# A change to a kernel

A Trainium2 kernel in raw Bass. Each change is traced through the code before it is run; then its result is given, and at the end why.

## The inputs

The reference program's inputs, by name, type and shape:

~~~text
x: float32 [64, 32, 128]
ctx_1024: float32 [64, 257, 128]
L0_xattn_Wv: float32 [128, 128]
L0_xattn_Wk: float32 [128, 128]
L0_xattn_Wq: float32 [128, 128]
L0_xattn_Wo: float32 [128, 128]
L0_xattn_bo: float32 [128]
L0_attn_W_dkv: float32 [128, 32]
L0_attn_W_uk: float32 [32, 512]
L0_attn_W_uv: float32 [32, 512]
L0_attn_W_dq: float32 [128, 64]
L0_attn_W_uq: float32 [64, 512]
L0_attn_W_qr: float32 [64, 256]
L0_attn_W_kr: float32 [128, 32]
L0_attn_W_out: float32 [512, 128]
L0_attn_idx_wq: float32 [128, 256]
L0_attn_idx_wk: float32 [128, 64]
L0_attn_idx_w: float32 [4]
L0_attn_raw_delta: float32 [16]
L0_ffn_w_router: float32 [8, 128]
L0_ffn_w_gate: float32 [8, 352, 128]
L0_ffn_w_up: float32 [8, 352, 128]
L0_ffn_w_down: float32 [8, 128, 352]
~~~

## The kernel

This version passes the check below. Parts that the changes do not touch are left out, as marked.

~~~python
import concourse.bass as bass
from concourse import mybir
from contextlib import ExitStack
import math
F32 = mybir.dt.float32
F32R = mybir.dt.float32r
ALU = mybir.AluOpType
ACT = mybir.ActivationFunctionType
AX = mybir.AxisListType
# ... lines 10 to 17 stand in the diff
NH, DH, DR = 8, 64, 32
CKV, CQ = 32, 64
E, I = 8, 352
TB = 4
U = E * I // 128
PARTS = 3
STARTS = [n for n in range(U) if n == 0 or 128 * n // I != (128 * n - 128) // I or (128 * n + 127) // I != (128 * n - 1) // I]
Q = len(STARTS)
def run_of(n):
    return max(q for q in range(Q) if STARTS[q] <= n)
# ... lines 28 to 31 left out
def bc(ap, shape):
    return ap.broadcast_to(shape)
def f(ap):
# ... lines 35 to 41 stand in the diff
        def sb(name, shape, dt=F32, stack=held):
            return stack.enter_context(nc.sbuf_tensor(name, shape, dt))
        def sem(name):
            return held.enter_context(nc.semaphore(name))
        X = sb("X", [128, T, D])
        I128 = sb("I128", [128, 128])
# ... lines 48 to 55 left out
        WA = sb("WA", [CQ, NH, 2, 32])
        Wvo = sb("Wvo", [128, 2, D])
        cosT = sb("cosT", [128, 16])
        sinT = sb("sinT", [128, 16])
# ... lines 60 to 66 stand in the diff
        GH, GL = sb("GH", [128, U, 128], F32R), sb("GL", [128, U, 128], F32R)
        UH, UL = sb("UH", [128, U, 128], F32R), sb("UL", [128, U, 128], F32R)
        WH, WL = sb("WH", [128, U, D], F32R), sb("WL", [128, U, D], F32R)
# ... lines 70 to 84 stand in the diff
        OT = sb("OT", [128, 128], F32, first)
        WqS, WkS, WvS, WoS = (sb(n, [128, 128], F32, first) for n in ("WqS", "WkS", "WvS", "WoS"))
        boB = sb("boB", [128, D], F32, first)
        HM = sb("HM", [128, G], F32, first)
        small = sb("small", [128, 6, 16], F32, first)
        cpos, spos = sb("cpos", [128, 16], F32, first), sb("spos", [128, 16], F32, first)
# ... lines 91 to 97 stand in the diff
        xl = sb("xl", [128, 2, 128], F32, second)
        xlT = sb("xlT", [128, 2, 128], F32, second)
        cqT = sb("cqT", [CQ, 2, 128], F32, second)
        RR = sb("RR", [128, 2, 9, 32], F32, second)
        AB = sb("AB", [128, 2, 9, 32], F32, second)
        EX = sb("EX", [128, 2, 9, 32], F32, second)
        LG = sb("LG", [128, 2, 9, 32], F32, second)
        SPL = sb("SPL", [128, 2, 9, 2, 16], F32, second)
        MC = sb("MC", [128, 2, 9, 2, 16], F32, second)
        MS = sb("MS", [128, 2, 9, 2, 16], F32, second)
        TT = sb("TT", [128, 2, 10, 2, 32], F32, second)
        XT = sb("XT", [128, 2, 5, 128], F32, second)
        SS = sb("SS", [128, 2, 8, 32], F32, second)
        SD = sb("SD", [128, 2, 8, 32], F32, second)
        SE = sb("SE", [128, 2, 8, 32], F32, second)
        SN = sb("SN", [128, 2, 8, 32], F32, second)
        PTb = sb("PTb", [128, 2, 8, 32], F32, second)
        CKB = sb("CKB", [128, 2, 4, 32], F32, second)
        nm8 = sb("nm8", [128, 2, 8], F32, second)
# ... lines 117 to 131 stand in the diff
        hH, hL = sb("hH", [128, 6, 512], F32R), sb("hL", [128, 6, 512], F32R)
        YS = sb("YS", [128, 512])
        PS = held.enter_context(nc.psum_tensor("PS", [128, 8, 512], F32))
        bank = [PS[:, i, :] for i in range(8)]
        in_x = [sem(f"in_x{n}") for n in range(4)]
        in_ident, in_sa, in_wqk, in_attn, in_moe, in_rot = (sem("in_" + n) for n in ("ident", "sa", "wqk", "attn", "moe", "rot"))
        in_ctx = [sem(f"in_ctx{j}") for j in range(4)]
        ln_step, std_ready, ln_out = sem("ln_step"), sem("std_ready"), sem("ln_out")
        x1_stats, x2_stats = sem("x1_stats"), sem("x2_stats")
        ln_turned, ln_copied = sem("ln_turned"), sem("ln_copied")
        q_ready, q_scaled = sem("q_ready"), sem("q_scaled")
        pad_set = sem("pad_set")
        x_biased = sem("x_biased")
        rot_step, rot_act = sem("rot_step"), sem("rot_act")
        absorbed, absorbed_out = sem("absorbed"), sem("absorbed_out")
        in_sel = sem("in_sel")
# ... lines 148 to 153 stand in the diff
            sem("o_summed"), sem("wo_done"), sem("x1_ready"))
        b = {n: sem("b_" + n) for n in (
            "xl", "turned", "xlT", "cqT", "kv", "q", "rr", "abs", "exp", "ln", "copied", "sp", "mc", "ms",
            "rot", "dup", "T", "xt_a", "xt_v", "s", "ss", "max", "sub", "se", "sum", "inv", "norm", "pt", "pv",
            "os", "o", "x2", "pe_ready", "kr", "ckv", "blocks")}
        c = {n: sem("c_" + n) for n in (
            "xe", "turned", "xeT", "xeH", "xeL", "logits", "tk", "pair", "comb", "combT", "ct", "cbm", "cb",
# ... lines 161 to 168 stand in the diff
            return 2 * i + s - 1
        LN_STEPS = 8
        def finish_norm(v, n):
            done = [LN_STEPS * n]
            def step(ins):
                ins.then_inc(ln_step, 1)
                done[0] += 1
                return done[0]
            half, dif, dev = lnt[:, 0, :], lnt[:, 1, :], lnt[:, 2, :]
# ... lines 178 to 194 left out
        def _(sp):
            sp.dma_start(small[:, 0, :], bc(raw_delta.unsqueeze(0), [128, 16])).then_inc(in_rot, 16)
            for dst, src in ((cpos, cos_pos), (spos, sin_pos), (BM, own_sequence)):
                sp.dma_start(dst[:, :], src).then_inc(in_rot, 16)
# ... lines 199 to 211 stand in the diff
                sp.dma_start(dst, src).then_inc(in_attn, 16)
# ... lines 213 to 218 stand in the diff
            sp.dma_start(UW[:, :, :], w_up).then_inc(in_moe, 16)
            sp.dma_start(DW[:, :, :], w_down).then_inc(in_moe, 16)
            sp.dma_start(wrT[:, :], w_router).then_inc(in_moe, 16)
            sp.dma_start(rank[:, :], expert_rank).then_inc(in_moe, 16)
            with sp.Fori(2, T) as i:
                for j in range(4):
                    load_ctx(4 * i + j, j)
            sp.wait_ge(x1_stats, 2 * T)
            sp.dma_start(SEL[:, :, :], expert_sel).then_inc(in_sel, 16)
            sp.sem_inc(out_free, 1)
            with sp.Fori(0, TB) as tb:
                sp.wait_ge(c["out"], 4 * tb + 4)
                sp.dma_start(out[bass.ds(tb * 512, 512), :].rearrange("(t p) d -> p t d", p=128), OUT[:, :, :]).then_inc(stored, 16)
                sp.wait_ge(stored, 16 * tb + 16)
# ... lines 233 to 252 stand in the diff
                if counts(k):
                    g.wait_ge(o_summed, k)
                g.tensor_tensor(O2[:, :, :], OM[:, 0:2, :], OM[:, 2:4, :], ALU.add).then_inc(o_halved, 1)
                g.wait_ge(o_halved, k + 1)
                if j == 0 and counts(unit):
# ... lines 258 to 268 stand in the diff
            for j in range(4):
                mask_queries(j, j)
            g.wait_ge(ln_out, T)
            for n in range(4):
# ... lines 273 to 278 stand in the diff
                for j in range(4):
                    step(4 * i + j, j, i)
            for k in range(B - 4, B):
                step(k, k % 4, T - 1, True)
            sum_heads(B - 1, 3, T - 1)
            g.wait_ge(in_sel, 16)
            g.tensor_copy(SELr[:, :, :], SEL[:, :, :]).then_inc(sel_ready, 1)
            def first_stage(i):
                for s in range(2):
# ... lines 288 to 291 left out
                    g.tensor_tensor(CKB[:, s, :, :], bc(TT[:, s, 8, 0, :].unsqueeze(1), [128, 4, 32]),
                                    bc(BM[:, :].unsqueeze(2), [128, 4, 32]), ALU.mult).then_inc(b["blocks"], 1)
                for s in range(2):
                    w = first_of(i, s)
                    g.wait_ge(b["sp"], w)
                    full = [128, 9, 2, 16]
                    g.tensor_tensor(MS[:, s, :, :, :], SPL[:, s, :, :, :], bc(sinT[:, :].unsqueeze(1).unsqueeze(1), full), ALU.mult).then_inc(b["ms"], 1)
# ... lines 299 to 314 left out
            def weighted(tb, n):
                q = run_of(n)
                at = U * tb + n
                g.wait_ge(c["cb"], Q * tb + q + 1)
                g.wait_ge(c["hu"], at + 1)
                if counts(at - 1):
# ... lines 321 to 327 stand in the diff
                for n in range(U):
                    weighted(tb, n)
        @block.scalar
        def _(a):
            a.wait_ge(in_rot, 64)
            a.activation(small[:, 1, :], small[:, 0, :], ACT.Exp, scale=-1.0).then_inc(rot_act, 1)
# ... lines 334 to 336 left out
            a.wait_ge(in_wqk, 96)
            root(a, 0)
            def normed_out(n):
                a.wait_ge(ln_turned, n + 1)
                a.activation(XLT[:, 512 * n:512 * n + 512], bank[n][:, :], ACT.Copy).then_inc(ln_copied, 1)
            def scale_queries(n):
# ... lines 343 to 385 stand in the diff
                for j in range(4):
                    step(4 * i + j, j)
            for k in range(B - 4, B):
                step(k, k % 4, True)
            root(a, 1)
            def normed_turned(i):
                for s in range(2):
                    a.wait_ge(b["turned"], first_of(i, s))
                    a.activation(xlT[:, s, :], bank[s][:, 0:128], ACT.Copy).then_inc(b["xlT"], 1)
            def softmax_exp(i):
                for s in range(2):
                    a.wait_ge(b["sub"], second_of(i, s))
                    a.activation(SE[:, s, :, :], SD[:, s, :, :], ACT.Exp, scale=(DH + DR) ** -0.5).then_inc(b["se"], 1)
            def softplus_exp(i):
                for s in range(2):
# ... lines 401 to 403 left out
                    a.activation(RR[:, s, 0:8, :], q[:, :, 1, :], ACT.Copy).then_inc(b["rr"], 1)
# ... lines 405 to 408 left out
                    a.activation(EX[:, s, :, :], AB[:, s, :, :], ACT.Exp, scale=-1.0).then_inc(b["exp"], 1)
            def softplus_log(i):
                for s in range(2):
                    w = first_of(i, s)
                    a.wait_ge(b["exp"], w)
                    a.activation(LG[:, s, :, :], EX[:, s, :, :], ACT.Ln, bias=1.0).then_inc(b["ln"], 1)
                for s in range(2):
                    q = bank[2 + s][:, :].rearrange("p (h c d) -> p h c d", c=2, d=32)
                    a.activation(TT[:, s, 0:8, 0, :], q[:, :, 0, :], ACT.Copy).then_inc(b["copied"], 1)
# ... lines 418 to 457 left out
            def spread(tb, q):
                a.wait_ge(c["cbm"], Q * tb + q + 1)
# ... lines 460 to 462 left out
                a.activation(CB[:, q % 2, :], bank[7][:, :], ACT.Copy).then_inc(c["cb"], 1)
            def hidden_high(tb, n):
# ... lines 465 to 469 left out
                a.activation(hH[:, slot(o), :], hc[:, o % 2, :], ACT.Copy).then_inc(c["hH"], 1)
            def summed(tb):
                a.wait_ge(c["down"], U * tb)
                a.activation(YS[:, :], bank[6][:, :], ACT.Copy).then_inc(c["ys"], 1)
            def block_of(tb, first=False):
                for n in range(U):
                    if n in STARTS and not (first and n == 0):
                        spread(tb, run_of(n))
                    gated(tb, n)
                    if n == 3 and not first:
                        summed(tb)
# ... lines 481 to 487 stand in the diff
                        hidden_high(tb, n)
            block_of(0, True)
            with a.Fori(1, TB) as tb:
# ... lines 491 to 495 left out
        def _(v):
# ... lines 497 to 499 left out
            v.tensor_scalar(sm(1), sm(1), 1.0, None, ALU.add).then_inc(rot_step, 1)
# ... lines 501 to 503 left out
            v.tensor_scalar(sm(2), sm(2), -math.pi, math.pi / 2, ALU.mult, ALU.add).then_inc(rot_step, 1)
            v.wait_ge(rot_step, 3)
            v.scalar_tensor_tensor(out=sm(4), in0=sm(2), scalar=-1.0, in1=sm(2), op0=ALU.mult, op1=ALU.max).then_inc(rot_step, 1)
            v.wait_ge(rot_step, 4)
            v.tensor_scalar(sm(4), sm(4), -1.0, math.pi / 2, ALU.mult, ALU.add).then_inc(rot_step, 1)
            v.wait_ge(rot_act, 3)
            v.scalar_tensor_tensor(out=sm(1), in0=sm(3), scalar=-2.0, in1=sm(5), op0=ALU.mult, op1=ALU.mult).then_inc(rot_step, 1)
            v.scalar_tensor_tensor(out=sm(2), in0=sm(3), scalar=2.0, in1=sm(3), op0=ALU.mult, op1=ALU.mult).then_inc(rot_step, 1)
# ... lines 512 to 514 left out
            v.tensor_tensor(cosT[:, :], cpos[:, :], sm(2), ALU.mult).then_inc(rot_step, 1)
            v.tensor_tensor(sm(0), spos[:, :], sm(1), ALU.mult).then_inc(rot_step, 1)
            v.tensor_tensor(sinT[:, :], spos[:, :], sm(2), ALU.mult).then_inc(rot_step, 1)
            v.tensor_tensor(sm(3), cpos[:, :], sm(1), ALU.mult).then_inc(rot_step, 1)
            v.wait_ge(rot_step, 12)
            v.tensor_tensor(cosT[:, :], cosT[:, :], sm(0), ALU.subtract).then_inc(rot_step, 1)
            v.tensor_tensor(sinT[:, :], sinT[:, :], sm(3), ALU.add).then_inc(rot_step, 1)
            for t in range(T):
                if t % 4 == 0:
                    v.wait_ge(in_x[t // 4], 16)
                v.bn_stats(ST[:, t, :], X[:, t, :]).then_inc(x1_stats, 1)
            v.wait_ge(x1_stats, T)
            finish_norm(v, 0)
            for t in range(T):
                v.tensor_scalar(XL[:, t, :], X[:, t, :], mean[:, t:t + 1], rstd[:, t:t + 1], ALU.subtract, ALU.mult).then_inc(ln_out, 1)
            def maxima(k):
                if counts(4 * k):
                    v.wait_ge(exped, 4 * k)
# ... lines 533 to 590 stand in the diff
            v.tensor_copy(Wvo[:, :, :].rearrange("p r n -> p (r n)"), bank[6][:, 0:256]).then_inc(absorbed_out, 1)
            v.wait_ge(x_biased, 4)
            for k in range(4):
                step(k, k, 0)
            with v.Fori(1, T - 1) as i:
                for j in range(4):
# ... lines 597 to 603 stand in the diff
            finish_norm(v, 1)
            def normed_tiles(i):
                for s in range(2):
                    t = 2 * i + s
                    v.tensor_scalar(xl[:, s, :], X[:, bass.ds(t, 1), :].rearrange("p t d -> p (t d)"),
                                    mean[:, bass.ds(t, 1)], rstd[:, bass.ds(t, 1)], ALU.subtract, ALU.mult).then_inc(b["xl"], 1)
            def centred_scores(i):
                for s in range(2):
# ... lines 612 to 616 left out
                    v.tensor_reduce(nm8[:, s, :], SS[:, s, :, :], AX.X, ALU.max).then_inc(b["max"], 1)
                    v.wait_ge(b["max"], w)
                    v.tensor_tensor(SD[:, s, :, :], SS[:, s, :, :], bc(nm8[:, s, :].unsqueeze(2), [128, 8, 32]), ALU.subtract).then_inc(b["sub"], 1)
# ... lines 620 to 623 left out
            def keys_and_values(i):
                for s in range(2):
                    v.tensor_copy(RR[:, s, 8, :], bank[s][:, 256 + CKV:256 + CKV + DR]).then_inc(b["kr"], 1)
                    v.tensor_copy(TT[:, s, 8:10, 0, :], bc(bank[s][:, 256:256 + CKV].unsqueeze(1), [128, 2, 32])).then_inc(b["ckv"], 1)
            def probabilities(i):
                for s in range(2):
                    w = second_of(i, s)
                    v.wait_ge(b["se"], w)
                    v.tensor_reduce(s8[:, s, :], SE[:, s, :, :], AX.X, ALU.add).then_inc(b["sum"], 1)
# ... lines 633 to 660 left out
            def residual2(i):
                for s in range(2):
                    v.wait_ge(b["o"], second_of(i, s))
                    xt = X[:, bass.ds(2 * i + s - 2, 1), :].rearrange("p t d -> p (t d)")
                    v.tensor_tensor(xt, bank[6 + s][:, 128:256], xt, ALU.add).then_inc(b["x2"], 1)
                for s in range(2):
                    v.wait_ge(b["x2"], second_of(i, s))
                    xt = X[:, bass.ds(2 * i + s - 2, 1), :].rearrange("p t d -> p (t d)")
# ... lines 669 to 701 left out
                v.tensor_scalar(xe[:, t, :], X[:, t, :], mean[:, t:t + 1], rstd[:, t:t + 1], ALU.subtract, ALU.mult).then_inc(c["xe"], 1)
# ... lines 703 to 754 left out
            def result(tb):
                v.wait_ge(c["yT"], tb)
                v.wait_ge(out_free, tb)
                for n in range(4):
                    v.tensor_tensor(OUT[:, n, :], bank[5][:, 128 * n:128 * n + 128],
                                    X[:, bass.ds(4 * (tb - 1) + n, 1), :].rearrange("p t d -> p (t d)"), ALU.add).then_inc(c["out"], 1)
# ... lines 761 to 774 left out
        def _(t):
            t.wait_ge(in_ident, 16)
            def turn_x(n):
                for m in range(4):
                    t.wait_ge(ln_out, 4 * n + m + 1)
                    ins = t.transpose(bank[n][:, 128 * m:128 * m + 128], XL[:, 4 * n + m, :], I128[:, :])
                ins.then_inc(ln_turned, 1)
# ... lines 782 to 789 stand in the diff
            project_queries(3)
            def absorb():
                t.wait_ge(in_attn, 16 * 6)
                for h in range(NH):
                    ins = t.matmul(bank[5][0:CQ, 32 * h:32 * h + 32], uqT[:, h, :], ukT[:, h, :], start=True, stop=True)
                ins.then_inc(absorbed, 1)
                t.wait_ge(v_copied, 2)
                for h in range(NH):
                    hp, r = h // 2, h % 2
                    ins = t.matmul(bank[6][32 * hp:32 * hp + 32, 128 * r:128 * r + 128], uvT[:, h, :], woutS[:, h, :], start=True, stop=True)
                ins.then_inc(absorbed, 1)
            def project_keys(k, j, unit):
                t.wait_ge(in_ctx[j % 4], 16 * (unit + j // 4) + 16)
                if counts(k):
# ... lines 804 to 817 stand in the diff
                t.wait_ge(k_copied, k + 1)
                if counts(4 * k):
# ... lines 820 to 875 stand in the diff
            t.wait_ge(q_scaled, 4)
            score(0, 0)
            project_keys(2, 2, 0)
# ... lines 879 to 883 left out
            with t.Fori(1, T - 1) as i:
                for j in range(4):
                    step(4 * i + j, j, i)
# ... lines 887 to 892 stand in the diff
            def turn_normed(i):
                for s in range(2):
                    t.wait_ge(b["xl"], first_of(i, s))
                    t.transpose(bank[s][:, 0:128], xl[:, s, :], I128[:, :]).then_inc(b["turned"], 1)
            def latent_scores(i):
                for s in range(2):
# ... lines 899 to 902 left out
                    for j in range(4):
                        for r in range(2):
                            rows, q = slice(64 * r, 64 * r + 64), slice(32 * j, 32 * j + 32)
                            ins = t.matmul(bank[4 + 2 * r + s][32 * j:32 * j + 32, 0:128],
                                           XT[rows, s, 4, q], XT[rows, s, 0:4, q], start=True, stop=True)
                    ins.then_inc(b["s"], 1)
# ... lines 909 to 918 left out
            def weigh_compressed(i):
                for s in range(2):
                    t.wait_ge(b["blocks"], second_of(i, s))
                    t.wait_ge(b["pt"], second_of(i, s))
                    for r in range(2):
                        probs = PTb[:, s, 4 * r:4 * r + 4, :].rearrange("p h q -> p (h q)")
                        ins = t.matmul(bank[4 + s][:, 256 + 128 * r:384 + 128 * r], probs,
                                       CKB[:, s, :, :].rearrange("p j d -> p (j d)"), start=True, stop=True)
                    ins.then_inc(b["pv"], 1)
            def latent_out(i):
                for s in range(2):
                    t.wait_ge(b["os"], second_of(i, s))
                    for r in range(2):
                        ins = t.matmul(bank[6 + s][:, 128:256], OS[:, s, r, :], Wvo[:, r, :], start=(r == 0), stop=(r == 1))
                    ins.then_inc(b["o"], 1)
            def turn_rotated(i):
                for s in range(2):
                    t.wait_ge(b["dup"], first_of(i, s))
                    t.wait_ge(b["copied"], first_of(i, s))
                    for n in range(5):
                        src = TT[:, s, 2 * n:2 * n + 2, :, :].rearrange("p h c d -> p (h c d)")
                        dst = bank[2 + s][:, 128 * n:128 * n + 128] if n < 4 else bank[4 + s][:, 128:256]
                        ins = t.transpose(dst, src, I128[:, :])
# ... lines 942 to 965 left out
            def route(n):
                t.wait_ge(c["xeT"], n + 1)
                for m in range(4 * n, 4 * n + 4):
                    ins = t.matmul(bank[4][:, E * m:E * m + E], xeT[:, 128 * m:128 * m + 128], wrT[:, :], start=True, stop=True)
                ins.then_inc(c["logits"], 1)
            for n in range(4):
                for m in range(4):
                    t.wait_ge(c["xe"], 4 * n + m + 1)
                    ins = t.transpose(bank[n][:, 128 * m:128 * m + 128], xe[:, 4 * n + m, :], I128[:, :])
# ... lines 975 to 982 left out
            def gate_and_up(tb, n):
                at = U * tb + n
                xh, xl_ = xeH[:, bass.ds(512 * tb, 512)], xeL[:, bass.ds(512 * tb, 512)]
                for name, wh, wl, bk in (("gate", GH, GL, n % 2), ("up", UH, UL, 2 + n % 2)):
                    if counts(at - 1):
                        t.wait_ge(c["silu"] if name == "gate" else c["hu"], at - 1)
                    for q, (w_, x_) in enumerate(((wh, xh), (wl, xh), (wh, xl_))):
                        ins = t.matmul(bank[bk][:, :], w_[:, n, :], x_, start=(q == 0), stop=(q == 2))
                    ins.then_inc(c[name], 1)
            def down(tb, n):
# ... lines 993 to 998 left out
                for q, (w_, h_) in enumerate(((WH, hH), (WL, hH), (WH, hL))):
                    ins = t.matmul(bank[6][:, :], w_[:, o, :], h_[:, slot(o), :], start=(o == 0 and q == 0),
                                   stop=(o == U - 1 and q == 2))
                ins.then_inc(c["down"], 1)
            def turn_back(tb):
                t.wait_ge(c["ys"], tb)
                t.wait_ge(out_free, tb)
                for n in range(4):
                    ins = t.transpose(bank[5][:, 128 * n:128 * n + 128], YS[:, 128 * n:128 * n + 128], I128[:, :])
                ins.then_inc(c["yT"], 1)
            def block_of(tb, first=False):
                for n in range(U):
# ... lines 1011 to 1013 left out
                    if first and n == 1:
                        t.wait_ge(c["comb"], 5)
                        t.wait_ge(c["zero"], 1)
                        turn_weights(0)
                        turn_weights(1)
                        t.wait_ge(c["ct"], 1)
                        spread(tb, 0)
                    if first and n == 2:
                        for m in (2, 3):
                            t.wait_ge(c["ct"], m - 1)
                            turn_weights(m)
                    if n >= 3 or not first:
                        down(tb, n)
                    if n == 6 and not first:
# ... lines 1028 to 1034 stand in the diff
            t.wait_ge(c["xeL"], 4)
            block_of(0, True)
            with t.Fori(1, TB) as tb:
                block_of(tb)
# ... lines 1039 to 1041 left out
def kernel(x, ctx_1024, L0_xattn_Wv, L0_xattn_Wk, L0_xattn_Wq, L0_xattn_Wo, L0_xattn_bo, L0_attn_W_dkv, L0_attn_W_uk,
           L0_attn_W_uv, L0_attn_W_dq, L0_attn_W_uq, L0_attn_W_qr, L0_attn_W_kr, L0_attn_W_out, L0_attn_idx_wq,
           L0_attn_idx_wk, L0_attn_idx_w, L0_attn_raw_delta, L0_ffn_w_router, L0_ffn_w_gate, L0_ffn_w_up, L0_ffn_w_down):
    import numpy as np
    import concourse.bacc as bacc
    from concourse.bass_utils import run_bass_kernel_spmd
# ... lines 1048 to 1060 stand in the diff
        "w_kv": np.concatenate([a(L0_attn_W_dkv), a(L0_attn_W_kr)], axis=1),
        "w_uqT": a(L0_attn_W_uq).reshape(CQ, NH, DH).transpose(2, 1, 0),
        "w_ukT": a(L0_attn_W_uk).reshape(CKV, NH, DH).transpose(2, 1, 0),
        "w_uvT": a(L0_attn_W_uv).reshape(CKV, NH, DH).transpose(2, 1, 0),
        "w_qr": a(L0_attn_W_qr).reshape(CQ, NH, DR),
        "w_out": a(L0_attn_W_out).reshape(NH, DH, D).transpose(1, 0, 2),
        "raw_delta": a(L0_attn_raw_delta),
        "w_router": a(L0_ffn_w_router).T,
        "w_gate": a(L0_ffn_w_gate).transpose(2, 0, 1).reshape(D, U, 128),
        "w_up": a(L0_ffn_w_up).transpose(2, 0, 1).reshape(D, U, 128),
        "w_down": a(L0_ffn_w_down).transpose(0, 2, 1).reshape(U, 128, D).transpose(1, 0, 2),
        "ident": np.eye(128, dtype=np.float32),
        "head_mask": ((p[:, None] // XD) % G == np.arange(G)[None, :]).astype(np.float32),
        "cos_pos": np.cos(angle).astype(np.float32),
        "sin_pos": np.sin(angle).astype(np.float32),
        "own_sequence": (p[:, None] // L == np.arange(4)[None, :]).astype(np.float32),
        "expert_rank": np.tile(E - np.arange(E, dtype=np.float32), (128, 1)),
        "expert_sel": chosen,
    }
    arrays = {n: np.ascontiguousarray(v) for n, v in arrays.items()}
# ... lines 1081 to 1086 stand in the diff
~~~

## The check

Each version is built for the chip and then run in the instruction-level simulator with its race detector on. The run must end, and the outputs must be finite and agree with the reference within bounds. A version can fail by a data race, a semaphore race, a deadlock, NaN or inf, wrong values, a read of memory that it has not written, or a refusal by the build. The simulator fills memory that was never written with NaN and refuses most reads of bytes that still belong to an earlier tile. The race detector takes semaphore waits and drains, with what follows from them, as order. Queue order serves between TensorE's matmuls and transposes, except in the row-tile case below; on another engine it does not order a compute instruction's write after an earlier compute instruction's read, whatever the distance. It also counts as data races, when nothing orders them, two engines on one PSUM bank and 32-partition quadrant, reads included; two matmuls from different row tiles of one tiling mode into one bank and quadrant; and two Pool instructions in which different Q7 cores both read or both write the same 16 partitions, the cores being counted from each operand's start partition. A wait on an engine's compute instruction covers its earlier compute instructions. Most reads of SBUF or PSUM bytes last written under another tensor's name are refused, padding included.

## Change 1, to the kernel above

~~~diff
--- before.py
+++ after.py
@@ -10,8 +10,7 @@
 B, L, D = 64, 32, 128
 S = 257
 SP = 258
-SQ = 260
-KC = SP // 3
+KC = 128
 XH, XD = 16, 8
 G = 4
 T = B * L // 128
@@ -35,7 +34,7 @@
     return ap.bitcast(F32)
 def counts(value):
     return not isinstance(value, int) or value > 0
-def build(nc, x, ctxT, wq, wk, wv, wo, bo, w_dq, w_kv, w_uqT, w_ukT, w_uvT, w_qr, w_out, raw_delta,
+def build(nc, x, ctxT, ctx_last, v_last, wq, wk, wv, wo, bo, w_dq, w_kv, w_uqT, w_ukT, w_uvT, w_qr, w_out, raw_delta,
           w_router, w_gate, w_up, w_down, ident, head_mask, cos_pos, sin_pos, own_sequence, expert_rank, expert_sel, out):
     held = ExitStack()
     with held:
@@ -60,7 +59,7 @@
         BM = sb("BM", [128, 4])
         wrT = sb("wrT", [128, E])
         rank = sb("rank", [128, E])
-        SELr = sb("SELr", [32, Q, 128], F32R)
+        SELr = sb("SELr", [128, Q, 128], F32R)
         GW = sb("GW", [128, U, 128])
         UW = sb("UW", [128, U, 128])
         DW = sb("DW", [128, U, D])
@@ -70,15 +69,20 @@
         first = ExitStack()
         XL = sb("XL", [128, T, D], F32, first)
         XLT = sb("XLT", [128, T * 128], F32, first)
-        CR = sb("CR", [128, 4, SP], F32, first)
-        KS = sb("KS", [128, 2, SP], F32, first)
-        V = sb("V", [KC, 4, 3, D], F32, first)
+        CR = sb("CR", [128, 4, S], F32, first)
+        KS = sb("KS", [128, 2, S], F32, first)
+        V = sb("V", [KC, 4, 2, D], F32, first)
         QM = sb("QM", [128, 4, G, L], F32, first)
-        PR = sb("PR", [128, 2, G, SQ], F32, first)
-        PT = sb("PT", [KC, 3, 512], F32, first)
+        PR = sb("PR", [128, 2, G, SP], F32, first)
+        HALF = sb("HALF", [128, 2, SP // 2], F32, first)
+        PT = sb("PT", [KC, 2, 512], F32, first)
+        CL = sb("CL", [128, B], F32, first)
+        VL = sb("VL", [B, D], F32, first)
+        VLB = sb("VLB", [128, B, D], F32, first)
+        PL = sb("PL", [128, 2, G, L], F32, first)
         nmax = sb("nmax", [128, G], F32, first)
         rsum, rinv = sb("rsum", [128, 2, G], F32, first), sb("rinv", [128, G], F32, first)
-        RI = sb("RI", [128, G, L], F32, first)
+        RI = sb("RI", [128, 2, G, L], F32, first)
         RM = sb("RM", [128, G, L], F32, first)
         OM = sb("OM", [128, G, L], F32, first)
         O2 = sb("O2", [128, 2, L], F32, first)
@@ -91,7 +95,7 @@
         uqT = sb("uqT", [DH, NH, CQ], F32, first)
         ukT = sb("ukT", [DH, NH, CKV], F32, first)
         uvT = sb("uvT", [DH, NH, CKV], F32, first)
-        woutS = PT[0:DH, 0:2, :].rearrange("p a n -> p (a n)").rearrange("p (h d) -> p h d", h=NH)
+        woutS = PT[0:DH, :, :].rearrange("p a n -> p (a n)").rearrange("p (h d) -> p h d", h=NH)
         first.close()
         OUT = sb("OUT", [128, 4, D])
         second = ExitStack()
@@ -117,15 +121,15 @@
         s8 = sb("s8", [128, 2, 8], F32, second)
         r8 = sb("r8", [128, 2, 8], F32, second)
         OS = sb("OS", [128, 2, 2, 128], F32, second)
-        SEL = sb("SEL", [32, Q, 128], F32, second)
+        SEL = sb("SEL", [128, Q, 128], F32, second)
         second.close()
         xe = sb("xe", [128, T, 128])
         xeH, xeL = sb("xeH", [128, T * 128], F32R), sb("xeL", [128, T * 128], F32R)
         tk = sb("tk", [128, 10, T, E])
         tm = sb("tm", [128, 8, T])
         cHi = sb("cHi", [128, T, E], F32R)
-        comb = sb("comb", [128, T, 32])
-        CT = sb("CT", [32, T * 128], F32R)
+        comb = xe
+        CT = sb("CT", [128, T * 128], F32R)
         hidden = sb("hidden", [128, 4, 2, 512])
         CB, sg, hu, hc = (hidden[:, n, :, :] for n in range(4))
         xeT = hidden[:, 2:4, :, :].rearrange("p a b n -> p (a b n)")
@@ -148,6 +152,8 @@
         sel_ready, wqr_in = sem("sel_ready"), sem("wqr_in")
         qm_ready, k_proj, v_proj, k_copied, v_copied = sem("qm_ready"), sem("k_proj"), sem("v_proj"), sem("k_copied"), sem("v_copied")
         scores, max_ready, exped, sums_inv = sem("scores"), sem("max_ready"), sem("exped"), sem("sums_inv")
+        p_halved, p_summed, last_ready = sem("p_halved"), sem("p_summed"), sem("last_ready")
+        in_last, vl_proj, vl_copied, vl_stored, in_vl = (sem(n) for n in ("in_last", "vl_proj", "vl_copied", "vl_stored", "in_vl"))
         p_turned, pt_act, pt_dve, i_spread, r_turned, r_copied = (sem("p_turned"), sem("pt_act"), sem("pt_dve"),
             sem("i_spread"), sem("r_turned"), sem("r_copied"))
         pv_done, o_masked, o_halved, o_summed, wo_done, x1_ready = (sem("pv_done"), sem("o_masked"), sem("o_halved"),
@@ -161,8 +167,6 @@
             "zero", "gate", "up", "silu", "hu", "hc", "hH", "hL", "down", "ys", "yT", "out", "w_hi", "w_lo")}
         stored, out_free = sem("stored"), sem("out_free")
         PAIRS = T // 2
-        def turned_bank(j, ch):
-            return bank[4 + (3 * j + ch) % 2]
         def first_of(i, s):
             return 2 * i + s + 1
         def second_of(i, s):
@@ -199,13 +203,14 @@
             for n in range(4):
                 sp.dma_start(X[:, 4 * n:4 * n + 4, :], x[512 * n:512 * n + 512, :].rearrange("(t p) d -> p t d", p=128)).then_inc(in_x[n], 16)
             sp.dma_start(I128[:, :], ident).then_inc(in_ident, 16)
+            sp.dma_start(CL[:, :], ctx_last).then_inc(in_last, 16)
             for dst, src in ((WqS, wq), (WkS, wk), (WvS, wv), (WoS, wo), (HM, head_mask)):
                 sp.dma_start(dst[:, :], src).then_inc(in_wqk, 16)
             sp.dma_start(boB[:, :], bc(bo.unsqueeze(0), [128, D])).then_inc(in_wqk, 16)
             def load_ctx(k, j):
                 if not isinstance(k, int) or k >= 4:
                     sp.wait_ge(v_proj, k - 3)
-                sp.dma_start(CR[:, j, 0:S], ctxT[:, bass.ds(k * S, S)]).then_inc(in_ctx[j], 16)
+                sp.dma_start(CR[:, j, :], ctxT[:, bass.ds(k * S, S)]).then_inc(in_ctx[j], 16)
             for j in range(4):
                 load_ctx(j, j)
             for dst, src in ((uqT[:, :, :], w_uqT), (ukT[:, :, :], w_ukT), (uvT[:, :, :], w_uvT), (woutS, w_out)):
@@ -213,6 +218,12 @@
             sp.dma_start(WA[:, :, 1, :], w_qr).then_inc(wqr_in, 16)
             sp.dma_start(WkvS[:, :], w_kv).then_inc(in_attn, 16)
             sp.dma_start(WdqS[:, :], w_dq).then_inc(in_attn, 16)
+            sp.wait_ge(vl_copied, 1)
+            sp.dma_start(v_last, VL[:, :]).then_inc(vl_stored, 16)
+            sp.wait_ge(vl_stored, 16)
+            for n in range(4):
+                own = v_last[16 * n:16 * n + 16, :].unsqueeze(0)
+                sp.dma_start(VLB[:, 16 * n:16 * n + 16, :], bc(own, [128, 16, D])).then_inc(in_vl, 16)
             for j in range(4):
                 load_ctx(4 + j, j)
             sp.dma_start(GW[:, :, :], w_gate).then_inc(in_moe, 16)
@@ -233,20 +244,31 @@
                 sp.sem_inc(out_free, 1)
         @block.gpsimd
         def _(g):
-            g.memset(CR[:, :, S:SP], 0.0).then_inc(pad_set, 1)
-            g.memset(PR[:, :, :, S:SQ], 0.0).then_inc(pad_set, 1)
+            g.memset(PR[:, :, :, S:SP], 0.0).then_inc(pad_set, 1)
             queries = XL[:, :, :].rearrange("p t d -> p (t d)")
             def mask_queries(k, j):
                 if counts(4 * k - 12):
                     g.wait_ge(scores, 4 * k - 12)
                 g.tensor_tensor(QM[:, j, :, :], bc(queries[:, bass.ds(k * L, L)].unsqueeze(1), [128, G, L]),
                                 bc(HM[:, :].unsqueeze(2), [128, G, L]), ALU.mult).then_inc(qm_ready, 1)
-            def spread_inverses(k):
+            def halve(k, j):
+                g.wait_ge(exped, 4 * k + 2)
+                if counts(k):
+                    g.wait_ge(p_summed, k)
+                half = SP // 2
+                g.tensor_tensor(HALF[:, :, :], PR[:, j % 2, 0:2, 0:half], PR[:, j % 2, 0:2, half:SP], ALU.add).then_inc(p_halved, 1)
+            def last_key(k, j):
+                g.wait_ge(exped, 4 * k + 4)
+                if counts(k - 1):
+                    g.wait_ge(pv_done, k - 1)
+                own = VLB[:, bass.ds(k, 1), :].rearrange("p b (g d) -> p (b g) d", g=G)
+                g.tensor_tensor(PL[:, j % 2, :, :], own, bc(PR[:, j % 2, :, S - 1:S], [128, G, L]), ALU.mult).then_inc(last_ready, 1)
+            def spread_inverses(k, j):
                 g.wait_ge(sums_inv, k + 1)
-                if counts(k):
-                    g.wait_ge(r_turned, k)
+                if counts(k - 1):
+                    g.wait_ge(r_turned, k - 1)
                 shape = [128, G, 4, XD]
-                g.tensor_tensor(RI[:, :, :].rearrange("p g (h d) -> p g h d", d=XD), bc(BM[:, :].unsqueeze(1).unsqueeze(3), shape),
+                g.tensor_tensor(RI[:, j % 2, :, :].rearrange("p g (h d) -> p g h d", d=XD), bc(BM[:, :].unsqueeze(1).unsqueeze(3), shape),
                                 bc(rinv[:, :].unsqueeze(2).unsqueeze(3), shape), ALU.mult).then_inc(i_spread, 1)
             def sum_heads(k, j, unit):
                 g.wait_ge(o_masked, k + 1)
@@ -258,11 +280,13 @@
                     g.wait_ge(wo_done, unit)
                 g.tensor_tensor(OT[:, L * j:L * j + L], O2[:, 0, :], O2[:, 1, :], ALU.add).then_inc(o_summed, 1)
             def step(k, j, unit, last=False):
-                spread_inverses(k)
+                halve(k, j)
+                last_key(k, j)
+                spread_inverses(k, j)
+                if not last:
+                    mask_queries(k + 4, j)
                 if not isinstance(k, int) or k >= 1:
                     sum_heads(k - 1, (j - 1) % 4, unit - (j == 0))
-                if not last:
-                    mask_queries(k + 4, j)
             g.wait_ge(in_wqk, 96)
             g.wait_ge(in_rot, 64)
             g.wait_ge(q_scaled, 1)
@@ -273,6 +297,8 @@
                 s = slice(4 * n, 4 * n + 4)
                 g.tensor_tensor(X[:, s, :], X[:, s, :], bc(boB[:, :].unsqueeze(1), [128, 4, D]), ALU.add).then_inc(x_biased, 1)
             g.wait_ge(q_scaled, 4)
+            g.wait_ge(in_vl, 64)
+            g.wait_ge(pad_set, 1)
             for k in range(4):
                 step(k, k, 0)
             with g.Fori(1, T - 1) as i:
@@ -321,7 +347,8 @@
                     g.wait_ge(c["hL"], at - 1)
                 g.tensor_tensor(hc[:, n % 2, :], hu[:, n % 2, :], CB[:, q % 2, :], ALU.mult).then_inc(c["hc"], 1)
             g.wait_ge(b["x2"], T)
-            g.memset(comb[:, :, 2 * E:32], 0.0).then_inc(c["zero"], 1)
+            g.wait_ge(c["turned"], 4)
+            g.memset(comb[:, :, 2 * E:128], 0.0).then_inc(c["zero"], 1)
             for n in range(U):
                 weighted(0, n)
             with g.Fori(1, TB) as tb:
@@ -343,43 +370,54 @@
                 a.wait_ge(q_ready, n + 1)
                 a.activation(XL[:, 4 * n:4 * n + 4, :].rearrange("p t d -> p (t d)"), bank[n][:, :], ACT.Copy,
                              scale=XD ** -0.5).then_inc(q_scaled, 1)
+            a.wait_ge(vl_proj, 1)
+            a.activation(VL[:, :], bank[6][0:B, 0:D], ACT.Copy).then_inc(vl_copied, 1)
             normed_out(0)
             for n in range(1, 4):
                 normed_out(n)
                 scale_queries(n - 1)
             scale_queries(3)
+            def k_copy(k, j):
+                a.wait_ge(k_proj, k + 1)
+                if counts(4 * k - 4):
+                    a.wait_ge(scores, 4 * k - 4)
+                a.activation(KS[:, j % 2, :], bank[7][:, 0:S], ACT.Copy).then_inc(k_copied, 1)
             def v_copy(k, j):
                 a.wait_ge(v_proj, k + 1)
                 if counts(k - 3):
                     a.wait_ge(pv_done, k - 3)
-                a.activation(V[:, j, :, :].rearrange("p c d -> p (c d)"), bank[6][0:KC, 0:3 * D], ACT.Copy).then_inc(v_copied, 1)
-            def exps(k, j, groups):
-                if 0 in groups:
-                    if counts(3 * k - 3):
-                        a.wait_ge(p_turned, 3 * k - 3)
-                    if counts(k - 1):
-                        a.wait_ge(sums_inv, k - 1)
-                for gr in groups:
+                a.activation(V[:, j, :, :].rearrange("p c d -> p (c d)"), bank[6][:, 0:2 * D], ACT.Copy).then_inc(v_copied, 1)
+            def exps(k, j):
+                if counts(k - 1):
+                    a.wait_ge(p_turned, 2 * k - 2)
+                    a.wait_ge(p_halved, k - 1)
+                    a.wait_ge(last_ready, k - 1)
+                    a.wait_ge(sums_inv, k - 1)
+                for gr in range(G):
                     a.wait_ge(max_ready, 4 * k + gr + 1)
-                    a.activation(PR[:, j % 2, gr, 0:S], bank[gr][:, 0:S], ACT.Exp, bias=nmax[:, gr:gr + 1],
-                                 accum_out=rsum[:, j % 2, gr:gr + 1]).then_inc(exped, 1)
-            def turned_copy(k, j):
-                a.wait_ge(p_turned, 3 * k + 2)
+                    src, bias = bank[gr][:, 0:S], nmax[:, gr:gr + 1]
+                    if gr < 2:
+                        a.activation(PR[:, j % 2, gr, 0:S], src, ACT.Exp, bias=bias).then_inc(exped, 1)
+                    else:
+                        a.activation(PR[:, j % 2, gr, 0:S], src, ACT.Exp, bias=bias, accum_out=rsum[:, j % 2, gr:gr + 1]).then_inc(exped, 1)
+            def turned_copy(k):
+                a.wait_ge(p_turned, 2 * k + 2)
                 if counts(k):
                     a.wait_ge(pv_done, k)
-                a.activation(PT[:, 1, :], turned_bank(j, 1)[0:KC, :], ACT.Copy).then_inc(pt_act, 1)
+                a.activation(PT[:, 1, :], bank[5][:, :], ACT.Copy).then_inc(pt_act, 1)
             def step(k, j, last=False):
-                more = not last or k + 1 < B
-                if more:
-                    exps(k + 1, j + 1, (0,))
+                if not last or k + 1 < B:
+                    exps(k + 1, j + 1)
+                turned_copy(k)
+                if not last or k + 3 < B:
+                    k_copy(k + 3, j + 3)
                 if not last or k + 2 < B:
                     v_copy(k + 2, (j + 2) % 4)
-                if more:
-                    exps(k + 1, j + 1, (1, 2, 3))
-                turned_copy(k, j)
             for k in range(2):
+                k_copy(k, k)
                 v_copy(k, k)
-            exps(0, 0, (0, 1, 2, 3))
+            exps(0, 0)
+            k_copy(2, 2)
             for k in range(4):
                 step(k, k)
             with a.Fori(1, T - 1) as i:
@@ -481,7 +519,7 @@
                     if first and n in (1, 2):
                         for m in (2 * n - 2, 2 * n - 1):
                             a.wait_ge(c["combT"], m + 1)
-                            a.activation(CT[:, 512 * m:512 * m + 512], bank[4 + m % 2][0:32, :], ACT.Copy).then_inc(c["ct"], 1)
+                            a.activation(CT[:, 512 * m:512 * m + 512], bank[4 + m % 2][:, :], ACT.Copy).then_inc(c["ct"], 1)
                         if n == 1:
                             spread(tb, 0)
                     if n >= 2 or not first:
@@ -533,58 +571,46 @@
                 for gr in range(G):
                     v.wait_ge(scores, 4 * k + gr + 1)
                     v.tensor_reduce(nmax[:, gr:gr + 1], bank[gr][:, 0:S], AX.X, ALU.max, negate=True).then_inc(max_ready, 1)
-            def k_copy(k, j):
-                v.wait_ge(k_proj, k + 1)
-                if counts(4 * k - 4):
-                    v.wait_ge(scores, 4 * k - 4)
-                v.tensor_copy(KS[:, j % 2, :], bank[7][:, 0:SP]).then_inc(k_copied, 1)
-            def inverses_copy(k):
-                v.wait_ge(r_turned, k + 1)
+            def turned_copy(k):
+                v.wait_ge(p_turned, 2 * k + 1)
                 if counts(k):
-                    v.wait_ge(o_masked, k)
-                v.tensor_copy(RM[:, :, :].rearrange("p h q -> p (h q)"), bank[6][:, 384:512]).then_inc(r_copied, 1)
+                    v.wait_ge(pv_done, k)
+                v.tensor_copy(PT[:, 0, :], bank[4][:, :]).then_inc(pt_dve, 1)
             def invert_sums(k, j):
+                v.wait_ge(p_halved, k + 1)
+                v.tensor_reduce(rsum[:, j % 2, 0:2], HALF[:, :, :], AX.X, ALU.add).then_inc(p_summed, 1)
+                v.wait_ge(p_summed, k + 1)
                 v.wait_ge(exped, 4 * k + 4)
                 if counts(k):
                     v.wait_ge(i_spread, k)
                 v.reciprocal(rinv[:, :], rsum[:, j % 2, :]).then_inc(sums_inv, 1)
-            def turned_copy(k, j, ch):
-                v.wait_ge(p_turned, 3 * k + ch + 1)
+            def own_blocks(k):
+                v.wait_ge(r_turned, k + 1)
                 if counts(k):
-                    v.wait_ge(pv_done, k)
-                v.tensor_copy(PT[:, ch, :], turned_bank(j, ch)[0:KC, :]).then_inc(pt_dve, 1)
-            def own_blocks(k):
+                    v.wait_ge(o_masked, k)
+                v.tensor_copy(RM[:, :, :].rearrange("p h q -> p (h q)"), bank[7][:, 0:128]).then_inc(r_copied, 1)
                 v.wait_ge(pv_done, k + 1)
                 v.wait_ge(r_copied, k + 1)
                 if counts(k):
-                    v.wait_ge(o_summed, k)
+                    v.wait_ge(o_halved, k)
                 v.tensor_tensor(OM[:, :, :], bank[7][:, 384:512].rearrange("p (h q) -> p h q", h=G), RM[:, :, :],
                                 ALU.mult).then_inc(o_masked, 1)
             def residual(unit):
                 v.wait_ge(wo_done, unit + 1)
                 xt = X[:, bass.ds(unit, 1), :].rearrange("p t d -> p (t d)")
-                v.tensor_tensor(xt, bank[6][:, 384:512], xt, ALU.add).then_inc(x1_ready, 1)
+                v.tensor_tensor(xt, bank[7][:, 128:256], xt, ALU.add).then_inc(x1_ready, 1)
                 v.wait_ge(x1_ready, unit + 1)
                 v.bn_stats(ST[:, bass.ds(unit, 1), :].rearrange("p t s -> p (t s)"), xt).then_inc(x1_stats, 1)
             def step(k, j, unit, last=False):
-                later = not isinstance(k, int) or k >= 1
-                if later:
-                    turned_copy(k - 1, (j - 1) % 4, 2)
-                if j == 1 and (not isinstance(unit, int) or unit >= 1):
-                    residual(unit - 1)
                 invert_sums(k, j)
                 if not last or k + 1 < B:
                     maxima(k + 1)
-                if later:
+                if not isinstance(k, int) or k >= 1:
                     own_blocks(k - 1)
-                turned_copy(k, j, 0)
-                if not last or k + 3 < B:
-                    k_copy(k + 3, j + 3)
-                inverses_copy(k)
-            k_copy(0, 0)
-            k_copy(1, 1)
+                if j == 1 and (not isinstance(unit, int) or unit >= 1):
+                    residual(unit - 1)
+                turned_copy(k)
             maxima(0)
-            k_copy(2, 2)
             v.wait_ge(absorbed, 1)
             v.tensor_copy(WA[:, :, 0, :], bank[5][0:CQ, 0:NH * 32].rearrange("p (h d) -> p h d", h=NH)).then_inc(absorbed_out, 1)
             v.wait_ge(absorbed, 2)
@@ -597,7 +623,6 @@
                     step(4 * i + j, j, i)
             for k in range(B - 4, B):
                 step(k, k % 4, T - 1, True)
-            turned_copy(B - 1, 3, 2)
             own_blocks(B - 1)
             residual(T - 1)
             v.wait_ge(x1_stats, 2 * T)
@@ -782,8 +807,10 @@
             def project_queries(n):
                 t.wait_ge(ln_copied, n + 1)
                 t.matmul(bank[n][:, :], WqS[:, :], XLT[:, 512 * n:512 * n + 512], start=True, stop=True).then_inc(q_ready, 1)
+            t.wait_ge(in_last, 16)
+            t.wait_ge(in_wqk, 96)
+            t.matmul(bank[6][0:B, 0:D], CL[:, :], WvS[:, :], start=True, stop=True).then_inc(vl_proj, 1)
             turn_x(0)
-            t.wait_ge(in_wqk, 96)
             for n in range(1, 4):
                 turn_x(n)
                 project_queries(n - 1)
@@ -804,14 +831,16 @@
                     t.wait_ge(k_copied, k)
                 if counts(k - 3):
                     t.wait_ge(o_masked, k - 3)
-                t.matmul(bank[7][:, 0:SP], WkS[:, :], CR[:, j % 4, :], start=True, stop=True).then_inc(k_proj, 1)
+                if j == 4 and counts(unit):
+                    t.wait_ge(x1_ready, unit)
+                t.matmul(bank[7][:, 0:S], WkS[:, :], CR[:, j % 4, :], start=True, stop=True).then_inc(k_proj, 1)
             def project_values(k, j):
                 if counts(k):
                     t.wait_ge(v_copied, k)
-                if counts(k - 2):
-                    t.wait_ge(r_copied, k - 2)
-                for ch in range(3):
-                    ins = t.matmul(bank[6][0:KC, D * ch:D * ch + D], CR[:, j, KC * ch:KC * ch + KC], WvS[:, :], start=True, stop=True)
+                else:
+                    t.wait_ge(vl_copied, 1)
+                for ch in range(2):
+                    ins = t.matmul(bank[6][:, D * ch:D * ch + D], CR[:, j, KC * ch:KC * ch + KC], WvS[:, :], start=True, stop=True)
                 ins.then_inc(v_proj, 1)
             def score(k, j):
                 t.wait_ge(qm_ready, k + 1)
@@ -820,56 +849,51 @@
                     t.wait_ge(exped, 4 * k)
                 for gr in range(G):
                     rows = slice(32 * gr, 32 * gr + 32)
-                    t.matmul(bank[gr][:, 0:SP], QM[rows, j % 4, :, :].rearrange("p h q -> p (h q)"), KS[rows, j % 2, :],
+                    t.matmul(bank[gr][:, 0:S], QM[rows, j % 4, :, :].rearrange("p h q -> p (h q)"), KS[rows, j % 2, :],
                              start=True, stop=True).then_inc(scores, 1)
             def turn(k, j, ch):
                 t.wait_ge(exped, 4 * k + 4)
-                if ch == 0:
-                    if counts(k):
-                        t.wait_ge(pt_act, k)
-                elif counts(2 * k + ch - 1):
-                    t.wait_ge(pt_dve, 2 * k + ch - 1)
+                if counts(k):
+                    t.wait_ge(pt_act if ch else pt_dve, k)
                 for gr in range(G):
-                    ins = t.transpose(turned_bank(j, ch)[0:KC, 128 * gr:128 * gr + 128],
+                    ins = t.transpose(bank[4 + ch][:, 128 * gr:128 * gr + 128],
                                       PR[:, j % 2, gr, KC * ch:KC * ch + KC], I128[:, :])
                 ins.then_inc(p_turned, 1)
-            def turn_inverses(k):
+            def turn_inverses(k, j):
                 t.wait_ge(i_spread, k + 1)
-                t.wait_ge(v_copied, min(k + 3, B) if isinstance(k, int) else k + 3)
-                t.transpose(bank[6][:, 384:512], RI[:, :, :].rearrange("p g r -> p (g r)"), I128[:, :]).then_inc(r_turned, 1)
+                t.transpose(bank[7][:, 0:128], RI[:, j % 2, :, :].rearrange("p g r -> p (g r)"), I128[:, :]).then_inc(r_turned, 1)
             def weigh(k, j):
                 t.wait_ge(k_copied, min(k + 4, B) if isinstance(k, int) else k + 4)
                 if counts(k):
                     t.wait_ge(o_masked, k)
+                t.wait_ge(last_ready, k + 1)
+                t.matmul(bank[7][:, 384:512], PL[:, j % 2, :, :].rearrange("p g d -> p (g d)"), I128[:, :], start=True, stop=False)
                 t.wait_ge(pt_act, k + 1)
-                t.wait_ge(pt_dve, 2 * k + 2)
-                for ch in range(3):
+                t.wait_ge(pt_dve, k + 1)
+                for ch in range(2):
                     for gr in range(G):
                         ins = t.matmul(bank[7][32 * gr:32 * gr + 32, 384:512], V[:, j, ch, 32 * gr:32 * gr + 32],
-                                       PT[:, ch, 128 * gr:128 * gr + 128], start=(ch == 0), stop=(ch == 2))
+                                       PT[:, ch, 128 * gr:128 * gr + 128], start=False, stop=(ch == 1))
                 ins.then_inc(pv_done, 1)
             def project_out(unit):
                 t.wait_ge(o_summed, 4 * unit + 4)
-                t.wait_ge(r_copied, min(4 * unit + 5, B) if isinstance(unit, int) else 4 * unit + 5)
-                t.matmul(bank[6][:, 384:512], OT[:, :], WoS[:, :], start=True, stop=True).then_inc(wo_done, 1)
+                t.matmul(bank[7][:, 128:256], OT[:, :], WoS[:, :], start=True, stop=True).then_inc(wo_done, 1)
             def step(k, j, unit, last=False):
                 if not last or k + 1 < B:
                     score(k + 1, j + 1)
-                if not last or k + 2 < B:
+                if not isinstance(k, int) or k >= 1:
+                    if last and j == 2:
+                        t.wait_ge(x1_ready, unit)
+                    weigh(k - 1, (j - 1) % 4)
                     if j == 1 and (not isinstance(unit, int) or unit >= 1):
-                        t.wait_ge(x1_ready, unit)
-                    project_values(k + 2, (j + 2) % 4)
-                if not isinstance(k, int) or k >= 1:
-                    weigh(k - 1, (j - 1) % 4)
+                        project_out(unit - 1)
+                    turn_inverses(k - 1, (j - 1) % 4)
                 turn(k, j, 0)
                 turn(k, j, 1)
+                if not last or k + 2 < B:
+                    project_values(k + 2, (j + 2) % 4)
                 if not last or k + 3 < B:
                     project_keys(k + 3, j + 3, unit)
-                turn(k, j, 2)
-                turn_inverses(k)
-                if j == 0 and (not isinstance(unit, int) or unit >= 1):
-                    project_out(unit - 1)
-            t.wait_ge(pad_set, 2)
             for k in range(2):
                 project_keys(k, k, 0)
                 project_values(k, k)
@@ -887,6 +911,7 @@
             for k in range(B - 4, B):
                 step(k, k % 4, T - 1, True)
             weigh(B - 1, 3)
+            turn_inverses(B - 1, 3)
             project_out(T - 1)
             t.wait_ge(wqr_in, 16)
             t.wait_ge(x1_ready, T)
@@ -1028,7 +1053,7 @@
                         turn_back(tb)
             def turn_weights(m):
                 for n in range(4):
-                    ins = t.transpose(bank[4 + m % 2][0:32, 128 * n:128 * n + 128], comb[:, 4 * m + n, :], I128[:, :])
+                    ins = t.transpose(bank[4 + m % 2][:, 128 * n:128 * n + 128], comb[:, 4 * m + n, :], I128[:, :])
                 ins.then_inc(c["combT"], 1)
             t.wait_ge(c["w_lo"], PARTS * E)
             t.wait_ge(sel_ready, 1)
@@ -1048,13 +1073,14 @@
     a = lambda v: np.asarray(v)
     p = np.arange(128)
     angle = (p[:, None] % L) * (1.0 / 10000.0 ** (2.0 * np.arange(16) / DR))[None, :]
-    chosen = np.zeros((32, Q, 128), np.float32)
+    chosen = np.zeros((128, Q, 128), np.float32)
     for q, n in enumerate(STARTS):
         e = (128 * n + p) // I
         chosen[e, q, p] = chosen[E + e, q, p] = 1.0
     arrays = {
         "x": a(x).reshape(B * L, D),
         "ctxT": a(ctx_1024).transpose(2, 0, 1).reshape(D, B * S),
+        "ctx_last": a(ctx_1024)[:, S - 1, :].T,
         "wq": a(L0_xattn_Wq).T, "wk": a(L0_xattn_Wk).T, "wv": a(L0_xattn_Wv).T, "wo": a(L0_xattn_Wo).T,
         "bo": a(L0_xattn_bo),
         "w_dq": a(L0_attn_W_dq),
@@ -1081,6 +1107,7 @@
     nc = bacc.Bacc("TRN2", target_bir_lowering=False, num_devices=1)
     aps = {n: nc.dram_tensor(n, v.shape, mybir.dt.from_np(v.dtype), kind="ExternalInput").ap() for n, v in arrays.items()}
     aps["out"] = nc.dram_tensor("out", (B * L, D), F32, kind="ExternalOutput").ap()
+    aps["v_last"] = nc.dram_tensor("v_last", (B, D), F32, kind="Internal").ap()
     build(nc, **aps)
     r = run_bass_kernel_spmd(nc, [arrays], core_ids=[0])
     return r.results[0]["out"].reshape(B, L, D)
~~~

### Trace

1. Hunks in order.
- Constants: SQ goes, KC becomes 128. `build` gains `ctx_last`, `v_last`.
- SELr, SEL, CT and `chosen` go to 128 partitions; `comb = xe`.
- First-phase buffers: CR and KS are 257 wide, V and PT have two chunks; HALF, CL, VL, VLB, PL are new; RI has two slots.
- Semaphores: p_halved, p_summed, last_ready, in_last, the vl group.
- SP: loads CL, stores VL to DRAM, broadcasts it into VLB.
- Pool: halve, last_key, reordered step, later zero memset.
- ACT: VL copy, k_copy, exps without accumulation for groups 0 and 1.
- DVE: one turned copy, summing HALF, RM and the residual from bank 7.
- PE: inverses and output projection move to bank 7; weigh starts with PL.

2. Space. The first group in bytes: XL+XLT 16384, CR 4112, KS 2056, V 4096, QM 2048, PR 8256, HALF 1032, PT 4096, CL+VL 768, VLB 32768, PL 1024, nmax/rsum/rinv 64, RI 1024, RM+OM+O2+OT 1792, weights 2048, boB+HM 528, small and positions 512, u-weights 4096. That is 86704. The old later group that reuses this place is OUT 2048, xe 8192, xeH+xeL 16384, tk 5120, tm+cHi 1024, comb 2048, CT 8192, hidden 16384, hH+hL 24576, YS 2048: 86016. The sum rises 688 bytes over one that passed. Printed permanent buffers are X 8192, I128 512, WA 2048, Wvo 1024, tables 208, SELr 14·512=7168, GW/UW/DW 33792, six splits 67584: 120528. The total is 207232, or about 5,600 below about 212,800; lines 48 to 55 are left out, but small statistics and weights are what remains.

3. VL path. `t.matmul(bank[6][0:B, 0:D], CL, WvS)` gives [64,128] after in_last 16 and in_wqk 96. ACT copies it; `project_values(0)` waits vl_copied 1 before bank 6 is reused. SP waits vl_copied, stores, waits vl_stored 16, then issues four broadcast reads; Pool waits in_vl 64, the full total of the four. Does SP's pause starve anyone? The first four contexts, X and attention weights are issued earlier, and VL needs none of the later loads.

4. Arithmetic of the split. Keys 0..255 are chunks 0 and 1; key 256 is PL[p,gr,d] = VLB[k]·PR[p,gr,256]. `PL.T @ I128` puts row 32gr+d, column p, exactly where V's block gr writes. HALF adds columns 0:129 and 129:258; column 257 is the zero pad, guarded by pad_set 1. The sums of groups 0 and 1 thus include key 256; groups 2 and 3 use accum_out over 0:257.

5. Accumulation flags. The PL matmul has start=True over 128 partitions; the eight V matmuls have start=False. The Trainium skill's PSUM page says first_mm clears a whole bank over the quadrants written, so another start in bank 7 in between would spoil the sum. None stands between them on the PE queue, and every other bank 7 matmul of the first phase is a single start/stop group.

6. Bank 7, middle step k. Order on PE: weigh(k-1), project_out if j==1, turn_inverses(k-1), project_keys(k+3).
- weigh waits k_copied k+3, so ACT's k_copy(k+2) is finished, and o_masked k-1, so own_blocks(k-2) is finished.
- own_blocks(k-1) first waits r_turned k, which follows both weigh and project_out; DVE cannot read early.
- project_keys(k+3) waits o_masked k. At j=1 it is called with j=4 and also waits x1_ready unit, covering the residual.
- k_copy(k+3) follows that projection and weigh(k) waits k_copied k+4, so ACT and DVE never meet there.

7. Tail of bank 7. At k=61 no keys are projected, so what protects residual(14) from weigh(61)? `if last and j == 2: t.wait_ge(x1_ready, unit)` with unit 15. At the end project_out(15) waits o_summed 64, which implies o_masked 64.

8. Slot reuse.
- exps(k) waits p_turned 2k-2, p_halved k-1, last_ready k-1, sums_inv k-1: all readers of PR and rsum from k-2. At k=1 slot 1 is fresh.
- KS: scores 4k-4 covers score(k-2). V: pv_done k-3 covers weigh(k-4).
- PL: pv_done k-1 covers weigh(k-2). RI: r_turned k-1 covers turn of k-2.
- HALF waits p_summed k; rinv waits i_spread k; OM waits o_halved k; RM waits o_masked k.
- DVE's write of rsum 0:2 after its own reciprocal of k-2 needs more than queue order: p_halved k+1 follows exped 4k+2, and that exps waited sums_inv k-1. Ordered.

9. Banks 4 and 5: turn(k) waits pt_dve k or pt_act k. Bank 5 at k=0 must follow the absorbed copy; that guard lies in the left-out lines 879 to 883, if there, and the old turn(0,1) had the same need with no printed wait of its own. This is not decided by the printed lines.

10. Deadlock, start. ACT: k0, v0, k1, v1, exps(0), k_copy(2). k_copy(2) needs k_proj 3, issued after score(0), whose KS 0 exists. Step 0: halve(0) wants exped 2; DVE inverts, then maxima(1) after score(1); exps(1) runs; turned copies follow turn(0); k_copy(3) follows project_keys(3). Step 1's weigh(0) then finds k_copied 4 and last_ready 1.

11. Deadlock, k=4u+1. project_out(u-1) wants o_summed 4u, from Pool step 4u, which wants o_masked 4u from DVE step 4u, fed by PE step 4u. Pool's sum_heads(4u) wants wo_done u, issued before turn_inverses(4u). DVE's residual follows. No cycle.

12. comb in xe. The new zeros wait `c["turned"]` 4 before touching columns 16:128, so no transpose still reads xe. turn_weights waits comb 5 and zero 1, so all 128 columns are valid. DVE's writes of columns 0:16 are left out; they derive from logits, which follow xeT. CT's rows 32 to 127 are finite zeros against zero selector rows.

13. Later buffers over VLB and the rest: second-phase writing begins after residual(15), which transitively follows the last Pool, ACT and PE uses; the SEL load waits x1_stats 2T.

14. Weighing. No fault followed from the printed lines. The riskiest new access is bank 7 shared by keys, inverses, products and output, closed by the x1_ready wait in project_keys and its tail twin. The doubts left are hidden lines around comb and absorbed_out. The forecast is a pass.

Verdict before the run: it passes the check (chance of passing: 83 in 100).

### Result

The version passed the check. It also gave the right result on a Trainium2 chip.

## Why change 1 passed

A near version failed with a data race:

~~~text
PsumBankConflict: PSUM bank conflict (core 0): PE WRITE(PS) and the earlier DVE READ(PS) both use PSUM bank 7, partitions 0-31, and nothing orders them: the earlier instruction is DVE instruction #644 and engine PE is only synchronized with DVE instructions through #643.
Prior Instruction I-2203 : DVE TensorTensor wait:S[wo_done]>=15 out=[dt.float32@X_set+1792:[[2048, 128], [1, 128]]] in=[dt.float32@PS_set+3712:[[4096, 128], [1, 128]], dt.float32@X_set+1792:[[2048, 128], [1, 128]]] op=AluOpType.add  update:S[x1_ready]++1
[cut]
~~~

From that version to this one:

~~~diff
--- before.py
+++ after.py
@@ -883,4 +883,6 @@
                     score(k + 1, j + 1)
                 if not isinstance(k, int) or k >= 1:
+                    if last and j == 2:
+                        t.wait_ge(x1_ready, unit)
                     weigh(k - 1, (j - 1) % 4)
                     if j == 1 and (not isinstance(unit, int) or unit >= 1):
~~~

PSUM bank 7 now holds keys, turned inverses, weighted values and the output projection, so no PE write there may overlap DVE's `residual` read. In the loop's `j == 1` steps `project_keys` is called with `j == 4` and waits `x1_ready`. At k = 61 that call is gone, since k + 3 = 64 is not below B.

The next PE write to bank 7 is `weigh(61)` in step 62. Its `o_masked` 61 covers `own_blocks(60)`, the DVE work just before `residual(14)`. Its `pt_dve` 62 would cover the residual, but it stands after the new PL matmul. The added `t.wait_ge(x1_ready, unit)`, with unit 15, is therefore the only guard for that matmul.

The near version lacks these two lines. Its message names the DVE add with `wo_done` >= 15 and X offset 1792 = 14·128, which is `residual(14)`. PE is synchronized only through #643, likely the `o_masked` multiply. The PE instruction is not named; the PL matmul is likely.

The deciding rule, two engines on one bank and quadrant, is the checker's and is in the message. The Trainium skill's PSUM page calls such an overlap a hardware error. The near version on a chip: not run.

The trace in hindsight. The forecast was right. Steps 6 and 7 decided it: the `x1_ready` wait in `project_keys`, its absence at k = 61, and the tail wait with unit 15 are exactly what the near version's failure turns on. Step 7 did not say that `pt_dve` 62 comes too late for the PL matmul.

The byte sums recount to 86704, 86016, 120528 and 207232.

Step 2's remainder ("small statistics and weights are what remains"), step 9's bank 5 guard and step 12's DVE writes ("they derive from logits") rested on left-out lines. The pass settles that the kernel fits, and that in the checked run bank 5 and comb are ordered; the printed lines do not show how.

To carry over. When several engines' uses are moved into one PSUM bank and a loop's guard sits inside a call that the tail skips, find the next PE write to that bank in the tail. Check that a wait stands before its first matmul, not only before later ones.
